# A change to a kernel

A Trainium2 kernel in raw Bass. Each change is traced through the code before it is run; then its result is given, and at the end why.

## The inputs

The reference program's inputs, by name, type and shape:

~~~text
x: float32 [1, 2048, 256]
ctx_2048: float32 [1, 1601, 512]
mask_S_fk1: float32 [2048]
mask_S_fk0: float32 [2048]
L0_xattn_Wq: float32 [256, 1024]
L0_xattn_Wk: float32 [512, 1024]
L0_xattn_Wv: float32 [512, 1024]
L0_xattn_Wo: float32 [1024, 256]
L0_xattn_bo: float32 [256]
L0_xattn_token_indices_A: int32 [2]
L0_xattn_token_indices_B: int32 [2]
L1_xattn_wq: float32 [256, 256]
L1_xattn_wk: float32 [512, 64]
L1_xattn_wv: float32 [512, 64]
L1_xattn_wo: float32 [256, 256]
L1_xattn_norm_w: float32 [256]
L2_xattn_Wq: float32 [256, 1024]
L2_xattn_Wk: float32 [512, 1024]
L2_xattn_Wv: float32 [512, 1024]
L2_xattn_Wo: float32 [1024, 256]
L2_xattn_bo: float32 [256]
L2_xattn_token_indices_A: int32 [2]
L2_xattn_token_indices_B: int32 [2]
L3_xattn_Wq: float32 [256, 1024]
L3_xattn_Wk: float32 [512, 1024]
L3_xattn_Wv: float32 [512, 1024]
L3_xattn_Wo: float32 [1024, 256]
L3_xattn_bo: float32 [256]
L3_xattn_token_indices_A: int32 [2]
L3_xattn_token_indices_B: int32 [2]
~~~

## The kernel

This version passes the check below. Parts that the changes do not touch are left out, as marked.

~~~python
from contextlib import ExitStack
import numpy as np
import concourse.bass as bass
from concourse import mybir
from concourse.alu_op_type import AluOpType as ALU
F32 = mybir.dt.float32
F32R = mybir.dt.float32r
I32 = mybir.dt.int32
ACT = mybir.ActivationFunctionType
AX = mybir.AxisListType
P128 = 128
BIG, HEADS, D = 3, 16, 64
GROUPS, D1 = 4, 16
ROUNDS = HEADS // GROUPS
NQ, NK, C, CC = 2048, 1601, 256, 512
PAIRS = HEADS // 2
QT, KT = NQ // P128, -(-NK // P128)
KREST = NK - (KT - 1) * P128
KP = NK + 1
KCH = [(0, 402), (402, 400), (802, 400), (1202, 400)]
JQ = NQ // 512
CT, CCT = C // P128, CC // P128
SUNITS = QT * len(KCH)
# ... lines 24 to 27 left out
QD = 32
# ... lines 29 to 39 left out
def rows_of(t):
    return KREST if t == KT - 1 else P128
# ... lines 42 to 82 left out
def ring_order():
    out = []
    for l in range(BIG):
        first = l * HEADS
        for q in range(QITEMS):
            out += [("s", first, i) for i in q_tiles(q)]
            if q == ROW_ITEM:
                out.append(("m", first, 0))
        for h in range(HEADS):
            for g in range(STEPS):
                for u in range(len(units(h, g))):
                    if takes_row(h, g, u):
                        out.append(("m", first + h + 1, 0))
                    if o_item(h, g, u) is not None:
                        out.append(("o", l * PAIRS + (h - 3) // 2, o_item(h, g, u)))
                    ahead, tiles = s_tiles(h, g, u)
                    out += [("s", first + h + ahead, i) for i in tiles]
                if takes_sums(h, g):
                    out.append(("z", first + h - 1, 0))
# ... lines 102 to 105 left out
RING_AT = {k: i for i, k in enumerate(RING)}
# ... lines 107 to 110 left out
def before_order():
    out = [("x", i, 0) for i in range(QT // 2)] + [("c", t, 0) for t in range(KT)]
    out += [("k", m, c) for m in range(2) for c in range(4)] + [("g", i, 0) for i in range(4)]
    for qd in range(QUADS):
        out += [("v", qd, t) for t in range(KT)]
        out += [("k", 2 + 4 * qd + i, c) for i in range(4) for c in range(4)]
    return out
def group_order():
    out = [("q", 0, j) for j in range(JQ)] + [("s", 0, i) for i in range(SUNITS)] + [("m", 0, 0)]
    for h in range(HEADS):
        for g in range(STEPS):
            for u in range(len(units(h, g))):
                if takes_row(h, g, u):
                    out.append(("m", h + 1, 0))
                if group_o_item(h, g, u) is not None:
                    out.append(("o", h // GROUPS - 1, group_o_item(h, g, u)))
                if group_q_item(h, g, u) is not None:
                    out.append(("q", h // GROUPS + 1, group_q_item(h, g, u)))
                ahead, tiles = s_tiles(h, g, u)
                out += [("s", h + ahead, i) for i in tiles]
            if takes_sums(h, g):
                out.append(("z", h - 1, 0))
    return out + [("z", HEADS - 1, 0)] + [("o", ROUNDS - 1, i) for i in range(8)]
GRING = group_order()
GRING_AT = {k: i for i, k in enumerate(GRING)}
# ... lines 136 to 139 left out
BEFORE = before_order()
BEFORE_AT = {k: i for i, k in enumerate(BEFORE)}
def attention_layers(nc, a):
    with ExitStack() as ctx:
        base = 16512
        def at(name, shape, offset, dt=F32):
            return nc.alloc_sbuf_tensor_at(name, shape, dt, offset=offset)
        def sem(name):
            return ctx.enter_context(nc.semaphore(name))
# ... lines 149 to 154 left out
        mpart = [at(f"mpart{b}", [128, QT, len(KCH)], o + 1536 + 256 * b) for b in range(2)]
# ... lines 156 to 182 left out
        P = at("P", [128, NP, JQ, 512], o)
# ... lines 184 to 186 left out
        PG = [at(f"PG{i}", [128, 512], o + 2048 * i) for i in range(NP * JQ)]
# ... lines 188 to 190 left out
        acc = [at(f"acc{b}", [128, JQ, 512], o + 8192 * b) for b in range(2)]
        wqh = at("wqh", [128, PAIRS, CT, 128], o, F32R)
        wql = at("wql", [128, PAIRS, CT, 128], o + 8192, F32R)
        xq = at("xq", [128, CT, NQ], o)
        o += 16384
        staging = [o + 4096 * i for i in range(5)] + staging
        stq = [at(f"stq{i}", [128, 2, 512], b, F32R) for i, b in enumerate(staging)]
        stw = [at(f"stw{i}", [128, 512], b) for i, b in enumerate(staging)]
        On = at("On", [128, NQ], o)
        o += 8192
        Oraw = at("Oraw", [128, 2, 512], o)
        Zs = at("Zs", [128, 512], o + 4096)
        R4 = at("R4", [128, 512], o + 6144)
        Z2 = at("Z2", [128, 2, 512], o + 4096)
        R = at("R", [128, 2, 512], o + 8192)
        o += 12288
        wo = [at(f"wo{b}", [128, C], o + 1024 * b) for b in range(2)]
        o += 2048
        o = main
        ch = at("ch", [128, CCT, KP], o, F32R)
        o += 25632
        cl = at("cl", [128, CCT, KP], o, F32R)
        o += 25632
        skh = [at(f"skh{b}", [128, KP], o + 12864 * b, F32R) for b in range(2)]
        skl = [at(f"skl{b}", [128, KP], o + 12864 * b + 6432, F32R) for b in range(2)]
        o += 2 * 12864
        wq_raw = [at(f"wq_raw{b}", [128, CT, 128], o + 1024 * b) for b in range(2)]
        wqs_h = [at(f"wqs_h{b}", [128, CT, 128], o + 2048 + 1024 * b, F32R) for b in range(2)]
        wqs_l = [at(f"wqs_l{b}", [128, CT, 128], o + 4096 + 1024 * b, F32R) for b in range(2)]
        o += 6144
        x_land = [at(f"x_land{i}", [128, QT // 2, C], o + 8192 * i) for i in range(2)]
        vt = at("vt", [128, KP], o)
        o += 16384
        c_land = at("c_land", [128, KT, CC], o)
        key, hit, hit2 = (at(n, [NROWS, KP], o + 6432 * i) for i, n in enumerate(("key", "hit", "hit2")))
        ext = at("ext", [NROWS, KP], o + 3 * 6432, F32R)
        o += 26624
        wv_raw = [at(f"wv_raw{b}", [128, CCT, 128], o + 2048 * b) for b in range(2)]
        wvh = at("wvh", [128, CCT, 4, 128], o + 4096, F32R)
        wvl = at("wvl", [128, CCT, 4, 128], o + 4096 + 8192, F32R)
        o += 4096 + 16384
        sv = at("sv", [128, 4, KT, 128], o)
        msk = at("msk", [2, NQ], o)
        bias_h = at("bias_h", [2, NQ], o + 8192, F32R)
        bias_l = at("bias_l", [2, NQ], o + 16384, F32R)
        o += 26624
        wk_raw = [at(f"wk_raw{b}", [128, CCT, 128], o + 2048 * b) for b in range(2)]
        wkh = [at(f"wkh{b}", [128, CCT, 128], o + 4096 + 2048 * b, F32R) for b in range(2)]
        wkl = [at(f"wkl{b}", [128, CCT, 128], o + 8192 + 2048 * b, F32R) for b in range(2)]
        o += 12288
        KG = [KS[1], KX[0], KS[0], KX[1]]
        GQ = [QX[0], QX[1], QS[2]]
        Q4hi, Q4lo = QS[0], QS[1]
        dK = dram("k_parts", (BIG * PAIRS, 2, 2, D, KP))
        dKG = dram("gk_parts", (2, 128, KP))
        dV = dram("v_tiles", (BIG * PAIRS, 128, KT, 128))
        dWq = dram("wq_parts", (BIG, 2, 128, PAIRS, CT, 128))
        dQ = dram("q_parts", (BIG * PAIRS, 2, 128, NQ))
        dExt = dram("key_rows", (BIG, NROWS, KP))
        dBias = dram("bias_rows", (2, 2, NQ))
        def bank(name):
            return ctx.enter_context(nc.psum_tensor(name, [128, 512], F32))
        ST = [bank(f"ST{i}") for i in range(3)]
        SS = [bank(f"SS{i}") for i in range(3)]
        OA, OB = bank("OA"), bank("OB")
        OAB = [OA, OB]
        PB = ST + SS + [OA, OB]
        GS = SS + [OB]
        GB = [ST[0], ST[1], OA, OB]
        d_xin, d_cin, d_msk, d_tok, d_key = sem("d_xin"), sem("d_cin"), sem("d_msk"), sem("d_tok"), sem("d_key")
        d_small = sem("d_small")
        d_wk = [sem(f"d_wk{b}") for b in range(2)]
        d_wv = [sem(f"d_wv{b}") for b in range(2)]
        d_wqr = [sem(f"d_wqr{b}") for b in range(2)]
        d_wqo = [sem(f"d_wqo{b}") for b in range(2)]
        d_k = [sem(f"d_k{b}") for b in range(2)]
        d_sv, d_bias, d_ext = sem("d_sv"), sem("d_bias"), sem("d_ext")
        pool_set, pool_sv, pool_vg = sem("pool_set"), sem("pool_sv"), sem("pool_vg")
        pe_set, act_set, dve_cl = sem("pe_set"), sem("act_set"), sem("dve_cl")
        act_wk, dve_wk = sem("act_wk"), sem("dve_wk")
# ... lines 271 to 276 stand in the diff
        d_wq, d_wo, d_m = sem("d_wq"), [sem(f"d_wo{b}") for b in range(2)], sem("d_m")
        d_s = [sem(f"d_s{b}") for b in range(3)]
        d_x = [sem(f"d_x{b}") for b in range(2)]
        d_v = [sem(f"d_v{b}") for b in range(2)]
        d_q = [sem(f"d_q{i}") for i in range(NSTG)]
        act_xh, dve_xl = sem("act_xh"), sem("dve_xl")
        pe_q, act_qh, act_qw, pool_ql = sem("pe_q"), sem("act_qh"), sem("act_qw"), sem("pool_ql")
        pe_s, pe_m, pe_o, pe_z = sem("pe_s"), sem("pe_m"), sem("pe_o"), sem("pe_z")
        dve_ss, act_z = sem("dve_ss"), sem("act_z")
        dve_m = sem("dve_m")
        pe_st, act_p, pe_pv = sem("pe_st"), sem("act_p"), sem("pe_pv")
        dve_a, pool_a = sem("dve_a"), sem("pool_a")
        act_o, dve_r, d_r, pool_on = sem("act_o"), sem("dve_r"), sem("d_r"), sem("pool_on")
        pe_out, dve_out, d_out = sem("pe_out"), sem("dve_out"), sem("d_out")
        gd_k, gd_wq, gd_wo = sem("gd_k"), sem("gd_wq"), sem("gd_wo")
        act_sq, pe_sq, dve_var = sem("act_sq"), sem("pe_sq"), sem("dve_var")
        dve_inv, act_rms, g_xq = sem("dve_inv"), sem("act_rms"), sem("g_xq")
        pool_ones, dve_sel = sem("pool_ones"), sem("dve_sel")
        gpe_q, gact_q, gpe_o = sem("gpe_q"), sem("gact_q"), sem("gpe_o")
        gd_q, gd_m = [sem(f"gd_q{b}") for b in range(3)], sem("gd_m")
        gpe_s, gdve_ss = sem("gpe_s"), sem("gdve_ss")
        gdve_m, gpe_m = sem("gdve_m"), sem("gpe_m")
        gpe_st, gact_p, gpe_pv = sem("gpe_st"), sem("gact_p"), sem("gpe_pv")
        gact_o, gpe_z = sem("gact_o"), sem("gpe_z")
        gact_z, gdve_r = sem("gact_z"), sem("gdve_r")
        gpool_on = sem("gpool_on")
        def wait(eng, s, value):
            if value > 0:
                eng.wait_ge(s, value)
        def wait_bank(eng, at):
            if at < len(PB):
                return
            kind, n, c = BEFORE[at - len(PB)]
            if kind == "x":
                eng.wait_ge(act_set, n + 1)
            elif kind == "c":
                eng.wait_ge(dve_cl, n + 1 if n < KT - 1 else KT + 1)
            elif kind == "g":
                eng.wait_ge(act_g, n + 1)
            elif kind == "v":
                eng.wait_ge(act_v, n * KT + c + 1)
            elif n == 1:
                eng.wait_ge(act_k, 4 * n + c + 1)
            else:
                eng.wait_ge(dve_k, 4 * (n if n == 0 else n - 1) + c + 1)
        def wait_ring(eng, at):
            if at < len(SS):
                return
            kind, n, i = RING[at - len(SS)]
            if kind == "z":
                eng.wait_ge(act_z, z_banks(n) + i + 1)
            else:
                eng.wait_ge(dve_ss, DVE_AT[kind, n, i])
        def wait_group_ring(eng, at):
            if at < len(GS):
                return
            kind, n, i = GRING[at - len(GS)]
            if kind == "z":
                eng.wait_ge(gact_z, n + 1)
            else:
                eng.wait_ge(gdve_ss, GDVE_AT[kind, n, i])
        def wait_group_q(eng, rnd):
            for h in range(GROUPS * rnd, GROUPS * rnd + GROUPS):
                eng.wait_ge(gd_q[h % 3], 64 * (h // 3 + 1))
        def wait_added(eng, H, t):
            if t == 0:
                t = 1
            wait(eng, dve_a, added_by(dve_tiles, H, t))
            wait(eng, pool_a, added_by(pool_tiles, H, t))
        def added_by(tiles, H, t):
            mine = tiles(H % HEADS)
            return adds_before(tiles, H) + 2 * (mine.index(t) + 1) if t in mine else 0
        def k_stored(m):
            return 32 + 64 * (m // 2) if m % 2 == 0 else 64 * (m // 2)
        def slot(H, t):
            return (KT * (H % HEADS) + t) % NP
        def s_loaded(H):
            return sum(16 * (7 if i % HEADS == 0 else 4) for i in range(H % 3, H + 1, 3))
        def r_spread(H):
            return 128 * (H + 1 - (H + 1) // HEADS)
# ... lines 357 to 360 left out
        def _(sp):
# ... lines 362 to 368 left out
            sp.dma_start(c_land[0:KREST, KT - 1, :], a["ctx"][1536:NK, :]).then_inc(d_cin, 16)
# ... lines 370 to 423 left out
            for qd in range(QUADS):
                if qd < BIG:
                    sp.wait_ge(dve_ext, qd + 1)
                    sp.dma_start(dExt[qd, 0:4, :], words(ext[1:NROWS, :])).then_inc(d_ext, 16)
                    sp.dma_start(dExt[qd, 4:5, :], words(ext[0:1, :])).then_inc(d_ext, 16)
                sp.wait_ge(act_v, KT * (qd + 1))
                for w in range(4):
                    sp.dma_start(dV[4 * qd + w, :, :, :], sv[:, w, :, :]).then_inc(d_sv, 16)
                for i in range(4):
                    store_k(2 + 4 * qd + i)
                    next_wk(2 + 4 * qd + i)
                    u, n = 4 * qd + 4 + i, 4 * qd + i
# ... lines 436 to 481 left out
            def spread(H):
                sp.wait_ge(dve_r, z_banks(H) + 1)
                wait(sp, pool_on, 4 * H)
                for j in range(JQ):
                    for half in range(2):
                        r = 64 * (j % 2) + 32 * half
# ... lines 488 to 561 left out
            def stack(to, hi, lo, order, done):
                for i, r in enumerate(order):
                    rows = QD if i < 3 else D1
                    src = (hi, lo)[r]
                    sp.dma_start(words(to[i * QD:i * QD + rows, :]), src[0:rows, :]).then_inc(done, 16)
            def group_q(h):
# ... lines 568 to 570 left out
                q = slice(g * QD, g * QD + QD)
# ... lines 572 to 576 left out
            def group_layer():
# ... lines 578 to 581 left out
                for g in range(GROUPS):
                    k = slice(g * QD, g * QD + QD)
# ... lines 584 to 631 left out
        def _(gp):
# ... lines 633 to 640 left out
            gp.memset(sv[64:128, :, KT - 1, :], 0.0).then_inc(pool_sv, 1)
            gp.wait_ge(pool_sv, 1)
            gp.wait_ge(act_g, 4)
            gp.memset(Vg[:, :, :].rearrange("p t (g d) -> p (t g) d", g=GROUPS)[:, :, D1:QD], 1.0).then_inc(pool_vg, 1)
            def divide(H, j):
                c, r, e = j // 2, slice(64 * (j % 2), 64 * (j % 2) + 64), H % 2
                if H % HEADS == HEADS - 1:
                    gp.wait_ge(dve_r, z_banks(H) + c + 1)
                else:
                    gp.wait_ge(d_r, r_spread(H))
                gp.wait_ge(act_o, 2 * H + c + 1)
                wait(gp, pe_o, 8 * (H // 2))
                wait(gp, pool_on, 4 * H + j)
                gp.tensor_tensor(On[64 * e:64 * e + 64, j * 512:(j + 1) * 512], Oraw[r, c, :], R[r, c, :], ALU.mult)\
                    .then_inc(pool_on, 1)
            def head(H):
                first = adds_before(pool_tiles, H)
                for t in range(3, KT):
                    k = rows_of(t)
                    if H % HEADS > 0 and t in (7, 8, 9, 10):
                        gp.wait_ge(pool_a, first + 2 * min(t - 3, len(pool_tiles(H % HEADS))))
                        divide(H - 1, t - 7)
                        gp.wait_ge(pool_on, 4 * H - 3 + t - 7)
                    if t not in pool_tiles(H % HEADS):
                        continue
                    for c in range(2):
                        q = slice(2 * c, 2 * c + 2)
                        out = acc[H % 2][0:k, q, :]
                        gp.wait_ge(act_p, HU * H + JQ * t + 2 * c + 2)
                        if t == 3:
                            gp.wait_ge(dve_a, added_by(dve_tiles, H, 2) - 1 + c)
                        else:
                            gp.wait_ge(pool_a, first + 2 * (t - 4) + c + 1)
                        gp.tensor_tensor(out, out, P[0:k, slot(H, t), q, :], ALU.add).then_inc(pool_a, 1)
            def group_divide(h):
                g = h % GROUPS
                gp.wait_ge(gdve_r, h + 1)
                if g == 0 and h > 0:
                    gp.wait_ge(gpe_o, 8 * (h // GROUPS))
                for j in range(JQ):
                    q = slice(j * QD, j * QD + QD)
                    gp.tensor_tensor(On[g * QD:g * QD + QD, j * 512:(j + 1) * 512], Oraw[q, h % 2, :], R[q, h % 2, :],
                                     ALU.mult).then_inc(gpool_on, 1)
            def group_layer():
                gp.wait_ge(pe_st, HU * HEADS)
                gp.wait_ge(pool_on, 4 * HEADS)
                for k in KG:
                    gp.memset(words(k[3 * QD:4 * QD, :]), 1.0).then_inc(pool_ones, 1)
                for h in range(HEADS):
                    group_divide(h)
            for l in range(BIG):
                for n in range(QITEMS * l, QITEMS * (l + 1)):
                    i = n % QITEMS % NSTG
                    gp.wait_ge(act_qw, n + 1)
                    gp.tensor_tensor(stq[i][:, 0, :], stw[i][:, :], stq[i][:, 1, :], ALU.subtract)\
                        .then_inc(pool_ql, 1)
                for h in range(HEADS):
                    head(l * HEADS + h)
                for j in range(JQ):
                    divide(l * HEADS + HEADS - 1, j)
                if l == 0:
                    group_layer()
        @block.tensor
        def _(pe):
            pe.wait_ge(pool_set, 4)
            pe.wait_ge(d_xin, 32)
            for i in range(QT // 2):
                at = BEFORE_AT["x", i, 0]
                wait_bank(pe, at)
                for k in range(4):
                    t, ct = 2 * i + k // 2, k % 2
                    last = pe.transpose(PB[at % 8][:, k * 128:(k + 1) * 128],
                                        x_land[t // 8][:, t % 8, ct * 128:(ct + 1) * 128], ident[:, :])
                last.then_inc(pe_set, 1)
            pe.wait_ge(d_cin, 64)
            for t in range(KT):
                at, k = BEFORE_AT["c", t, 0], rows_of(t)
                wait_bank(pe, at)
                for ct in range(CCT):
                    last = pe.transpose(PB[at % 8][:, ct * 128:ct * 128 + k],
# ... lines 721 to 739 stand in the diff
                wait_bank(pe, at)
                for t in range(4 * i, min(4 * i + 4, KT)):
                    k, c = rows_of(t), (t - 4 * i) * 128
                    last = pe.transpose(PB[at % 8][0:k, c:c + 128], vt[:, t * 128:t * 128 + k], ident[:, :])
# ... lines 744 to 760 stand in the diff
                    pe.wait_ge(d_s[H % 3], s_loaded(H))
                wait_ring(pe, at)
                qt, (o, w) = i // len(KCH), KCH[i % len(KCH)]
                pe.matmul(SS[at % 3][:, 0:w], QS[H % 3][0:SROWS, qt * 128:(qt + 1) * 128], KS[H % 3][0:SROWS, o:o + w],
                          start=True, stop=True).then_inc(pe_s, 1)
            def transpose_max(H):
                at = RING_AT["m", H, 0]
                pe.wait_ge(dve_m, H + 1)
                wait_ring(pe, at)
                pe.transpose(SS[at % 3][0:QT, 0:128], negm[:, :], ident[:, :]).then_inc(pe_m, 1)
            def scores(H, t, j):
                n, k = HU * H + JQ * t + j, rows_of(t)
                if t == 0 and j == 0:
                    pe.wait_ge(d_x[H % 2], 48 * (H // 2 + 1))
                    pe.wait_ge(d_m, 16 * (H + 1))
                u = n % (HU * HEADS)
                if u < 3:
                    pe.wait_ge(act_qw, QITEMS * (H // HEADS) + max(i for i in range(QITEMS) if i % 3 == n % 3) + 1)
                wait(pe, act_p, n - 2)
                bank, q = ST[n % 3][0:k, :], slice(j * 512, (j + 1) * 512)
                pe.matmul(bank, KX[H % 2][:, t * 128:t * 128 + k], QX[H % 2][:, q], start=True, stop=False)
                pe.matmul(bank, KS[H % 3][0:MXROW + 1, t * 128:t * 128 + k], QS[H % 3][0:MXROW + 1, q],
                          start=False, stop=True).then_inc(pe_st, 1)
            def values(H, t):
                k, e, n = rows_of(t), H % 2, H // 2
                if t == 0:
                    pe.wait_ge(d_v[n % 2], 16 * (n // 2 + 1))
                    wait(pe, act_o, 2 * H)
                for j in range(JQ):
                    r = 64 * (j % 2)
                    last = pe.matmul(OAB[j // 2][r:r + 64, :], Vp[n % 2][0:k, t, 64 * e:64 * e + 64],
                                     P[0:k, slot(H, t), j, :], start=t == 0, stop=t == KT - 1)
                last.then_inc(pe_pv, 1)
            def sums(H):
                at = RING_AT["z", H, 0]
                wait_added(pe, H, KT - 1)
                wait_ring(pe, at)
                for j in range(JQ):
                    last = pe.matmul(SS[at % 3][32 * j:32 * j + 32, :], ones[:, 0:32], acc[H % 2][:, j, :],
                                     start=True, stop=True)
                last.then_inc(pe_z, 1)
            def last_sums(H):
                own = range(KT - 2, KT)
                wait_added(pe, H, own[0] - 1)
                for c in range(2):
                    at = RING_AT["z", H, c]
                    wait_ring(pe, at)
                    for e in range(2):
                        bank, j = SS[at % 3][64 * e:64 * e + 64, :], 2 * c + e
                        pe.matmul(bank, ones[:, 0:64], acc[H % 2][:, j, :], start=True, stop=False)
                        for t in own:
                            k = rows_of(t)
                            last = pe.matmul(bank, ones[0:k, 0:64], P[0:k, slot(H, t), j, :],
                                             start=False, stop=t == KT - 1)
                    last.then_inc(pe_z, 1)
            def output(n, i):
                at, ct, j = RING_AT["o", n, i], i % CT, i // CT
                if i == 0:
                    pe.wait_ge(d_wo[n % 2], 16 * (n // 2 + 1))
                if ct == 0:
                    pe.wait_ge(pool_on, 4 * (2 * n + 1) + j + 1)
                wait_ring(pe, at)
                pe.matmul(SS[at % 3][:, :], wo[n % 2][:, ct * 128:(ct + 1) * 128], On[:, j * 512:(j + 1) * 512],
                          start=True, stop=True).then_inc(pe_o, 1)
            def q_phase(l):
                H0 = l * HEADS
                wait(pe, act_p, HU * H0)
                pe.wait_ge(d_wq, 32 * (l + 1))
                for q in range(QITEMS):
                    n, p, j = QITEMS * l + q, q // JQ, slice(q % JQ * 512, q % JQ * 512 + 512)
                    if p == 0:
                        pe.wait_ge(dve_xl, JQ * l + q + 1)
                    if q >= 3:
                        pe.wait_ge(act_qw, n - 2)
                    if l == 0 and q < 4:
                        for b in (q,) if q < 3 else range(3, 8):
                            wait_bank(pe, 8 + max(i for i in range(len(BEFORE)) if i % 8 == b))
                    bank = ST[q % 3][:, :]
                    for ct in range(CT):
                        pe.matmul(bank, wqh[:, p, ct, :], xh[:, ct, j], start=ct == 0, stop=False)
                        pe.matmul(bank, wqh[:, p, ct, :], xl[:, ct, j], start=False, stop=False)
                        last = pe.matmul(bank, wql[:, p, ct, :], xh[:, ct, j], start=False, stop=ct == CT - 1)
                        if ct == CT - 1:
                            last.then_inc(pe_q, 1)
                        tiles = q_tiles(q)
                        for i in tiles[len(tiles) * ct // CT:len(tiles) * (ct + 1) // CT]:
# ... lines 847 to 852 left out
            def head(l, h):
                H = l * HEADS + h
                for g in range(STEPS):
                    for u, (on, t, j) in enumerate(units(h, g)):
# ... lines 857 to 874 left out
            def group_project(rnd, j):
# ... lines 876 to 880 left out
                for ct in range(CT):
                    last = pe.matmul(GS[at % 4][:, :], gwq[:, ct, :], xq[:, ct, j * 512:(j + 1) * 512],
                                     start=ct == 0, stop=ct == CT - 1)
                last.then_inc(gpe_q, 1)
            def group_s(h, i):
# ... lines 886 to 889 left out
                qt, (o, w) = i // len(KCH), KCH[i % len(KCH)]
# ... lines 891 to 897 left out
            def group_scores(h, t, j):
                n, k = HU * h + JQ * t + j, rows_of(t)
# ... lines 900 to 904 left out
            def group_values(h, t):
                k, g = rows_of(t), h % GROUPS
                if t == 0:
                    wait(pe, gact_o, h)
                for j in range(JQ):
                    last = pe.matmul(OA[j * QD:j * QD + QD, :], Vg[0:k, t, g * QD:g * QD + QD],
                                     PG[slot(h, t) * JQ + j][0:k, :], start=t == 0, stop=t == KT - 1)
                last.then_inc(gpe_pv, 1)
# ... lines 913 to 917 left out
            def group_output(rnd, i):
                at, ct, j = GRING_AT["o", rnd, i], i % CT, i // CT
                if i == 0:
                    pe.wait_ge(gd_wo, 16 * (rnd + 1))
                if ct == 0:
                    pe.wait_ge(gpool_on, 4 * GROUPS * rnd + 4 * (GROUPS - 1) + j + 1)
                wait_group_ring(pe, at)
                pe.matmul(GS[at % 4][:, :], gwo[:, ct * 128:(ct + 1) * 128], On[:, j * 512:(j + 1) * 512],
                          start=True, stop=True).then_inc(gpe_o, 1)
            def group_head(h):
                for g in range(STEPS):
                    for u, (on, t, j) in enumerate(units(h, g)):
# ... lines 930 to 944 left out
            def group_layer():
                pe.wait_ge(act_p, HU * HEADS)
                pe.wait_ge(act_o, 2 * HEADS)
                for j in range(JQ):
                    pe.wait_ge(act_sq, j + 1)
                    for ct in range(CT):
                        last = pe.matmul(GB[j][:, :], ones[:, :], PG[2 * j + ct][:, :], start=ct == 0, stop=ct == CT - 1)
                    last.then_inc(pe_sq, 1)
# ... lines 953 to 978 left out
            for t in range(QT):
                if t >= 3:
                    pe.wait_ge(dve_out, t - 2)
                for ct in range(CT):
                    last = pe.transpose(ST[t % 3][:, ct * 128:(ct + 1) * 128], xacc[:, ct, t * 128:(t + 1) * 128],
                                        ident[:, :])
                last.then_inc(pe_out, 1)
        @block.scalar
        def _(act):
# ... lines 988 to 992 left out
            def split_x(l, j):
                if l == 0 and j == 0:
                    act.wait_ge(d_ext, 32 * BIG)
                q = slice(j * 512, j * 512 + 512)
                copy(xh[:, :, q], xacc[:, :, q]).then_inc(act_xh, 1)
            for i in range(QT // 2):
                act.wait_ge(pe_set, i + 1)
                copy(xacc[:, :, 2 * i * 128:(2 * i + 2) * 128].rearrange("p c (t q) -> p c t q", t=2),
                     PB[BEFORE_AT["x", i, 0] % 8][:, :].rearrange("p (t c q) -> p c t q", t=2, c=2)).then_inc(act_set, 1)
            for t in range(KT):
                bank, k = PB[BEFORE_AT["c", t, 0] % 8][:, :].rearrange("p (c k) -> p c k", c=CCT), rows_of(t)
                act.wait_ge(pe_set, QT // 2 + t + 1)
                copy(ch[:, :, t * 128:t * 128 + k], bank[:, :, 0:k]).then_inc(act_set, 1)
            copy(ch[:, :, NK:KP], bank[:, :, KREST - 1:KREST]).then_inc(act_set, 1)
            def split_wk(m):
                act.wait_ge(d_wk[m % 2], 16 * (m // 2 + 1))
                wait(act, pe_k, 4 * (m - 1))
                copy(wkh[m % 2][:, :, :], wk_raw[m % 2][:, :, :]).then_inc(act_wk, 1)
            def split_wv(u):
                act.wait_ge(d_wv[u % 2], 16 * (u // 2 + 1))
                wait(act, pe_v, KT * (u // 4))
                copy(wvh[:, :, u % 4, :], wv_raw[u % 2][:, :, :]).then_inc(act_wv, 1)
# ... lines 1015 to 1018 left out
            def take_k(m):
                for c, (o, w) in enumerate(KCH):
                    act.wait_ge(pe_k, 4 * m + c + 1)
                    bank = PB[BEFORE_AT["k", m, c] % 8]
                    if m == 1:
                        copy(vt[:, o:o + w], bank[:, 0:w]).then_inc(act_k, 1)
                    else:
                        if c == 0 and m >= 2:
                            wait(act, d_k[m % 2], k_stored(m - 2))
                        copy(skh[m % 2][:, o:o + w], bank[:, 0:w]).then_inc(act_k, 1)
# ... lines 1029 to 1036 left out
            for i in range(4):
                act.wait_ge(pe_g, i + 1)
                c = min(4, KT - 4 * i)
                k = rows_of(4 * i + c - 1)
                copy(Vg[0:k, 4 * i:4 * i + c, :], PB[BEFORE_AT["g", i, 0] % 8][0:k, 0:c * 128]
                     .rearrange("k (t d) -> k t d", t=c)).then_inc(act_g, 1)
            act.wait_ge(pool_sv, 1)
            for qd in range(QUADS):
                wait(act, d_sv, 64 * qd)
                for t in range(KT):
                    k = rows_of(t)
                    act.wait_ge(pe_v, KT * qd + t + 1)
                    copy(sv[0:k, :, t, :], PB[BEFORE_AT["v", qd, t] % 8][0:k, :].rearrange("k (w d) -> k w d", w=4))\
                        .then_inc(act_v, 1)
                for i in range(4):
                    m, u, n = 2 + 4 * qd + i, 4 * qd + 4 + i, 4 * qd + i
# ... lines 1053 to 1058 left out
                    if qd == QUADS - 1:
                        split_x(0, i)
            def exps(H, t):
# ... lines 1062 to 1069 left out
                for j in range(JQ):
                    n, k = HU * H + JQ * t + j, rows_of(t)
# ... lines 1072 to 1140 left out
            def group_exps(h, t, j):
                n, k, at = HU * h + JQ * t + j, rows_of(t), KT * h + t
# ... lines 1143 to 1146 left out
            def group_head(h):
                for g in range(STEPS):
                    if takes_sums(h, g - 1):
                        group_take_z(h - 1)
                    for u, (on, t, j) in enumerate(units(h, g)):
# ... lines 1152 to 1155 left out
            def group_layer():
                act.wait_ge(pe_pv, KT * HEADS)
                act.wait_ge(pe_z, z_banks(HEADS))
                for j in range(JQ):
                    act.wait_ge(dve_ss, DVE_AT["o", PAIRS - 1, 2 * j + 1])
                    for ct in range(CT):
                        last = act.activation(PG[2 * j + ct][:, :], xacc[:, ct, j * 512:(j + 1) * 512], ACT.Square)
                    last.then_inc(act_sq, 1)
                for j in range(JQ):
                    q = slice(j * 512, (j + 1) * 512)
# ... lines 1166 to 1182 left out
        def _(dve):
# ... lines 1184 to 1191 left out
            for t in range(KT):
                bank, k = PB[BEFORE_AT["c", t, 0] % 8][:, :].rearrange("p (c k) -> p c k", c=CCT), rows_of(t)
                dve.wait_ge(act_set, QT // 2 + t + 1 + (t == KT - 1))
                q = slice(t * 128, t * 128 + k)
                dve.tensor_tensor(cl[:, :, q], bank[:, :, 0:k], ch[:, :, q], ALU.subtract).then_inc(dve_cl, 1)
            dve.tensor_tensor(cl[:, :, NK:KP], bank[:, :, KREST - 1:KREST], ch[:, :, NK:KP], ALU.subtract)\
                .then_inc(dve_cl, 1)
            def split_wk(m):
                dve.wait_ge(act_wk, m + 1)
                dve.tensor_tensor(wkl[m % 2][:, :, :], wk_raw[m % 2][:, :, :], wkh[m % 2][:, :, :], ALU.subtract)\
                    .then_inc(dve_wk, 1)
            def split_wv(u):
                dve.wait_ge(act_wv, u + 1)
                dve.tensor_tensor(wvl[:, :, u % 4, :], wv_raw[u % 2][:, :, :], wvh[:, :, u % 4, :], ALU.subtract)\
# ... lines 1206 to 1210 left out
            def take_k(m):
                for c, (o, w) in enumerate(KCH):
                    dve.wait_ge(act_k, 4 * m + c + 1)
                    bank = PB[BEFORE_AT["k", m, c] % 8]
                    dve.tensor_tensor(skl[m % 2][:, o:o + w], bank[:, 0:w], skh[m % 2][:, o:o + w], ALU.subtract)\
                        .then_inc(dve_k, 1)
            def key_rows(l):
                if l == 0:
# ... lines 1219 to 1224 left out
                    dve.tensor_scalar(tok_add[:, :, :], tok[:, :, :], 0.0, float(NK), ALU.is_lt, ALU.mult).then_inc(dve_tok, 1)
# ... lines 1226 to 1253 left out
            def split_x(l, j):
                q = slice(j * 512, j * 512 + 512)
                dve.wait_ge(act_xh, JQ * l + j + 1)
                dve.tensor_tensor(xl[:, :, q], xacc[:, :, q], xh[:, :, q], ALU.subtract).then_inc(dve_xl, 1)
            for qd in range(QUADS):
                if qd < BIG:
                    key_rows(qd)
                for i in range(4):
                    m, u, n = 2 + 4 * qd + i, 4 * qd + 4 + i, 4 * qd + i
# ... lines 1263 to 1268 left out
                    if qd == QUADS - 1:
                        split_x(0, i)
            def s_max(H, i):
                dve.wait_ge(pe_s, SUNITS * H + i + 1)
                w, c = KCH[i % len(KCH)][1], i % len(KCH)
                dve.tensor_reduce(mpart[H % 2][:, i // len(KCH), c:c + 1], SS[RING_AT["s", H, i] % 3][:, 0:w],
# ... lines 1275 to 1283 left out
            def add(H, t):
                k = rows_of(t)
                for c in range(2):
                    q = slice(2 * c, 2 * c + 2)
# ... lines 1288 to 1306 left out
            def add_output(n, i):
                dve.wait_ge(pe_o, 8 * n + i + 1)
                x, bank = xacc[:, i % CT, i // CT * 512:i // CT * 512 + 512], SS[RING_AT["o", n, i] % 3]
                if n % PAIRS == 0:
                    dve.wait_ge(d_small, 16 * (BIG + 1))
                    dve.scalar_tensor_tensor(x, bank[:, :], bo[:, n // PAIRS, i % CT:i % CT + 1], x, ALU.add, ALU.add)\
                        .then_inc(dve_ss, 1)
                else:
                    dve.tensor_tensor(x, bank[:, :], x, ALU.add).then_inc(dve_ss, 1)
# ... lines 1316 to 1355 left out
            def group_lo(rnd, j):
                q = slice(j * 512, (j + 1) * 512)
                dve.wait_ge(gact_q, 4 * rnd + j + 1)
                dve.tensor_tensor(Q4lo[:, q], GS[GRING_AT["q", rnd, j] % 4][:, :], Q4hi[:, q], ALU.subtract).then_inc(gdve_ss, 1)
            def group_s_max(h, i):
                w, c = KCH[i % len(KCH)][1], i % len(KCH)
                dve.wait_ge(gpe_s, h * SUNITS + i + 1)
                dve.tensor_reduce(mpart[h % 2][:, i // len(KCH), c:c + 1], GS[GRING_AT["s", h, i] % 4][:, 0:w],
# ... lines 1364 to 1376 left out
            def group_add(rnd, i):
                ct, j = i % CT, i // CT
                dve.wait_ge(gpe_o, 8 * rnd + i + 1)
                x = xacc[:, ct, j * 512:(j + 1) * 512]
# ... lines 1381 to 1397 left out
            def group_layer():
# ... lines 1399 to 1402 left out
                def scaled(j):
                    q = slice(j * 512, (j + 1) * 512)
                    dve.wait_ge(act_rms, j + 1)
                    for ct in range(CT):
                        last = dve.scalar_tensor_tensor(xq[:, ct, q], xacc[:, ct, q], nw[:, ct:ct + 1], On[:, q],
                                                        ALU.mult, ALU.mult)
                    last.then_inc(g_xq, 1)
                for j in range(JQ):
                    q = slice(j * 512, (j + 1) * 512)
# ... lines 1412 to 1441 left out
def kernel(**inp):
# ... lines 1443 to 1452 left out
    for l, k in enumerate(big):
# ... lines 1454 to 1476 left out
    arrays = {
# ... lines 1478 to 1480 left out
        "wq": columns(wq, CT), "wk": columns(wk, CCT), "wv": columns(wv, CCT),
# ... lines 1482 to 1487 left out
        "key": np.tile(np.minimum(np.arange(KP), NK - 1).astype(f), (NROWS, 1)),
# ... lines 1489 to 1496 left out
~~~

## The check

Each version is built for the chip and then run in the instruction-level simulator with its race detector on. The run must end, and the outputs must be finite and agree with the reference within bounds. A version can fail by a data race, a semaphore race, a deadlock, NaN or inf, wrong values, a read of memory that it has not written, or a refusal by the build. The simulator fills memory that was never written with NaN and refuses most reads of bytes that still belong to an earlier tile.

## Change 1, to the kernel above

~~~diff
--- before.py
+++ after.py
@@ -271,6 +271,7 @@
         act_wv, dve_wv = sem("act_wv"), sem("dve_wv")
         act_wq, dve_wq = sem("act_wq"), sem("dve_wq")
         pe_k, act_k, dve_k = sem("pe_k"), sem("act_k"), sem("dve_k")
+        pe_half = sem("pe_half")
         pe_g, act_g = sem("pe_g"), sem("act_g")
         pe_v, act_v = sem("pe_v"), sem("act_v")
         dve_bias, dve_tok, dve_ext = sem("dve_bias"), sem("dve_tok"), sem("dve_ext")
@@ -721,19 +722,32 @@
                                         c_land[0:k, t, ct * 128:(ct + 1) * 128], ident[0:k, 0:k])
                 last.then_inc(pe_set, 1)
             pe.wait_ge(dve_cl, KT + 1)
-            def project_k(m):
+            def in_halves(fours, banks, terms, done):
+                for half in range(2):
+                    for two in range(2):
+                        if half == 1:
+                            pe.wait_ge(pe_half, 4 * fours + 2 * two + 2)
+                        for i in range(len(terms[0])):
+                            for n in (2 * two, 2 * two + 1):
+                                r = slice(64 * ((n + half) % 2), 64 * ((n + half) % 2) + 64)
+                                w, x = terms[n][i]
+                                last = pe.matmul(banks[n], w[r, :], x[r, :], start=half == 0 and i == 0,
+                                                 stop=half == 1 and i + 1 == len(terms[0]))
+                                if i + 1 == len(terms[0]):
+                                    last.then_inc(done if half == 1 else pe_half, 1)
+            def project_k(m, fours):
                 pe.wait_ge(dve_wk, m + 1)
+                b, banks, terms = m % 2, [], []
                 for c, (o, w) in enumerate(KCH):
-                    at, b, k = BEFORE_AT["k", m, c], m % 2, slice(o, o + w)
+                    at, k = BEFORE_AT["k", m, c], slice(o, o + w)
                     wait_bank(pe, at)
-                    bank = PB[at % 8][:, 0:w]
-                    for ct in range(CCT):
-                        pe.matmul(bank, wkh[b][:, ct, :], ch[:, ct, k], start=ct == 0, stop=False)
-                        pe.matmul(bank, wkh[b][:, ct, :], cl[:, ct, k], start=False, stop=False)
-                        last = pe.matmul(bank, wkl[b][:, ct, :], ch[:, ct, k], start=False, stop=ct == CCT - 1)
-                    last.then_inc(pe_k, 1)
+                    banks.append(PB[at % 8][:, 0:w])
+                    terms.append([(x, y) for ct in range(CCT) for x, y in (
+                        (wkh[b][:, ct, :], ch[:, ct, k]), (wkh[b][:, ct, :], cl[:, ct, k]),
+                        (wkl[b][:, ct, :], ch[:, ct, k]))])
+                in_halves(fours, banks, terms, pe_k)
             for m in range(2):
-                project_k(m)
+                project_k(m, m)
             pe.wait_ge(act_k, 8)
             for i in range(4):
                 at = BEFORE_AT["g", i, 0]
@@ -744,17 +758,26 @@
                 last.then_inc(pe_g, 1)
             for qd in range(QUADS):
                 pe.wait_ge(dve_wv, 4 * qd + 4)
-                for t in range(KT):
-                    at, k = BEFORE_AT["v", qd, t], slice(t * 128, t * 128 + rows_of(t))
-                    wait_bank(pe, at)
-                    bank = PB[at % 8][0:rows_of(t), :]
-                    for ct in range(CCT):
-                        pe.matmul(bank, ch[:, ct, k], wvh[:, ct, :, :], start=ct == 0, stop=False)
-                        pe.matmul(bank, ch[:, ct, k], wvl[:, ct, :, :], start=False, stop=False)
-                        last = pe.matmul(bank, cl[:, ct, k], wvh[:, ct, :, :], start=False, stop=ct == CCT - 1)
-                    last.then_inc(pe_v, 1)
+                for v in range(KT // 4):
+                    banks, terms = [], []
+                    for t in range(4 * v, 4 * v + 4):
+                        at, k = BEFORE_AT["v", qd, t], slice(t * 128, t * 128 + 128)
+                        wait_bank(pe, at)
+                        banks.append(PB[at % 8][:, :])
+                        terms.append([(x, y) for ct in range(CCT) for x, y in (
+                            (ch[:, ct, k], wvh[:, ct, :, :]), (ch[:, ct, k], wvl[:, ct, :, :]),
+                            (cl[:, ct, k], wvh[:, ct, :, :]))])
+                    in_halves(2 + 7 * qd + v, banks, terms, pe_v)
+                at, k = BEFORE_AT["v", qd, KT - 1], slice((KT - 1) * 128, NK)
+                wait_bank(pe, at)
+                bank = PB[at % 8][0:KREST, :]
+                for ct in range(CCT):
+                    pe.matmul(bank, ch[:, ct, k], wvh[:, ct, :, :], start=ct == 0, stop=False)
+                    pe.matmul(bank, ch[:, ct, k], wvl[:, ct, :, :], start=False, stop=False)
+                    last = pe.matmul(bank, cl[:, ct, k], wvh[:, ct, :, :], start=False, stop=ct == CCT - 1)
+                last.then_inc(pe_v, 1)
                 for i in range(4):
-                    project_k(2 + 4 * qd + i)
+                    project_k(2 + 4 * qd + i, 5 + 7 * qd + i)
             def s_tile(H, i):
                 at = RING_AT["s", H, i]
                 if i == 0:
~~~

### Trace

1. The hunks in order.
- Hunk 1 adds one semaphore, `pe_half`.
- Hunk 2 adds `in_halves(fours, banks, terms, done)`, which splits each 128-row contraction into rows 0:64 and 64:128 over four PSUM banks. It waits on and increments `pe_half`. `project_k` gains `fours`, waits for its four banks first, then calls `in_halves` with `pe_k`.
- Hunk 3 does the V projection in three groups of four tiles through `in_halves` with `pe_v`. Tile KT-1 keeps the old 128-row form. `project_k` there gets `5 + 7 * qd + i`.

2. Hunk 1: is there room for one more semaphore? The printed `sem(...)` calls come to roughly 110 to 120 with the `d_q` list, and only a few lines near them are left out. The Trainium skill gives 256 on the core, of which some are reserved, and the new name fits. Only the tensor engine increments it and only the tensor engine waits on it.

3. Which rows does each pass take? `r = slice(64 * ((n + half) % 2), ...)`.
- Half 0: n=0 takes 0:64, n=1 takes 64:128, n=2 takes 0:64, n=3 takes 64:128.
- Half 1: 64:128, 0:64, 64:128, 0:64.
- Each n gets both halves once. `w[r, :]` and `x[r, :]` use the same r, so the stationary and moving rows match.
- There are CCT=4 column tiles times 3 products, so `len(terms[0])` is 12. Each bank receives 24 matmuls, the sum of the old 12 full ones.

4. Are the operands legal? Both start at partition 0 or 64 with 64 rows, the output is `PB[at % 8][:, 0:w]` or `[:, :]` at partition 0, and w is at most 512, one bank. Row positions 0 and 64 are among the starts the Trainium skill allows. For V, `x = wvh[:, ct, :, :]` is [128,4,128] and `x[r, :]` gives two indices to three dimensions. NumPy-like indexing keeps the last one whole, giving [64,4,128], 512 elements as before. The stationary is `ch[:, ct, k]`, 128 columns. The dtype stays F32R, and no separate weight load is written.

5. Do the start and stop flags hold? `start=half == 0 and i == 0` is true once per bank, and the output covers all 128 partitions, so that matmul clears the bits of the whole bank and sets them for its columns. The other 23 accumulate. Groups n=0 and n=1 are open together but lie in different banks, so neither clears the other's bits. `stop` is true at half 1, i=11 only. The sums are complete when `done` rises.

6. Can two row tiles write one bank at once? This is the warned hazard: different row tiles in one bank collide, and queue order alone does not prevent it. In half 0 bank n=0 is written only from rows 0:64; in half 1 only from 64:128. Between them stands `pe.wait_ge(pe_half, 4 * fours + 2 * two + 2)`. For fours=0, half 0 raises `pe_half` to 1 (n=0), 2 (n=1), 3 (n=2), 4 (n=3). Half 1 waits for 2 before n=0,1 and 4 before n=2,3. The increments sit on the last matmul of each n, so value 2 covers all 24 matmuls of banks 0 and 1.

7. Could value 2 be met by the wrong matmuls, say n=0 and n=2 with n=1 still running? By then n=2 and n=3 have been issued, and they occupy the same row groups as n=0 and n=1. The tensor engine page says matmuls end in program order, with row-tiled traces included. So n=1's increment comes before n=2's, and 2 means n=0 and n=1. The remaining risk is only a detector that orders row tiles more weakly than that.

8. Does `fours` count the calls without gaps? The first two calls give 0, 1. For qd=0, V gives 2, 3, 4 and K gives 5, 6, 7, 8. For qd=1, V begins at 2+7=9. With QUADS covering 24 pairs in fours there are six quads; qd=5 has V at 37, 38, 39 and K at 40 to 43. Each call adds exactly 4, so before call f the value is 4f. A wait neither passes on old counts nor asks for more than the issued half 0 supplies.

9. Does waiting for four banks before any matmul make a cycle? `wait_bank` at ring place at looks at place at-8. The x and c entries fill 0 to 20.
- K0 takes 21 to 24 and waits for 13 to 16, c tiles 5 to 8. K1 takes 25 to 28 and waits for c tiles 9 to 12.
- g takes 29 to 32. V tiles 0 to 3 take 33 to 36 and wait for 25 to 28, K1, through `act_k`.
- V 4 to 7 wait for g; V 8 to 11, at 41 to 44, wait for V 0 to 3. V 12, at 45, waits for V 4 at 37.
- K2, at 46 to 49, waits for V 5 to 8; K3 at 50 to 53 waits for V 9 to 12; K4 waits for K2.
- In quad 1, V starts at 62 and waits for 54 to 57, which is K4.

Every group of four looks back only to places already issued in full, since at+3-8 is below at. No wait falls inside its own group.

10. Do those consumers need something the tensor engine now withholds? The K evacuations wait on `pe_k` for their own chunk and on earlier stores. The V evacuations wait on `act_v`'s matching `pe_v` and on `d_sv`, for stores of the preceding quad. `split_wk(m)` waits for `pe_k` 4(m-1), the end of projection m-2; `split_wv(u)` for KT * (u//4), an earlier quad's end. None names a count beyond work already issued. Some placing lines of these calls are left out, but the waits before the groups, `dve_wk` and `dve_wv`, keep their values and positions.

11. Do `pe_k` and `pe_v` still mean what readers expect? At half 1, i=11, the order is n=0, n=1, then n=2, n=3, so `pe_k` rises chunk by chunk. ACT's `pe_k >= 4 * m + c + 1` thus names chunk c, and that bank has no later write. ACT may read bank 0 while n=2 and n=3 run, in other banks. V adds 4+4+4+1=13=KT per quad, matching `KT * qd + t + 1`.

12. Are weights overwritten early? ACT rewrites `wkh[m % 2]` after `pe_k >= 4 * (m - 1)`. That value is the last half-1 increment of m-2, after all its half-0 reads in matmul order. `wvh` is freed by `pe_v` at KT per quad, raised by tile 12, the last reader. Both hold.

13. V tile ranges: KT=13, KT//4=3, so t runs 0 to 11, all 128 rows. Tile 12 uses `slice(1536, 1601)`, KREST=65, the old loop unchanged. Its 128-row matmuls write a bank cleared through `wait_bank`, apart from the four just written: place 45 is bank 5, the group 41 to 44 banks 1 to 4. The next in-halves group, 46 to 49, takes banks 6, 7, 0, 1. Bank 1 was V 8's, guarded by `act_v` through place 41.

14. Weighing: no fault was found. The riskiest access is the half-1 write from the other row tile into a bank still being summed, closed by `pe.wait_ge(pe_half, 4 * fours + 2 * two + 2)` with the increment on each bank's last half-0 matmul. The residual doubts are the detector's view of row-tile completion order and partial indexing of a 3-D pattern. The forecast is a pass.

Verdict before the run: it passes the check (chance of passing: 86 in 100).

### Result

The version passed the check. It also gave the right result on a Trainium2 chip.

## Why change 1 passed

A near version failed with a data race:

~~~text
PsumBankConflict: PSUM bank conflict (core 0): PE WRITE(OA) and the earlier PE WRITE(OA) both use PSUM bank 6, partitions 0-31, and nothing orders them: the earlier instruction is PE instruction #86 and engine PE is only synchronized with PE instructions through #84. PSUM collision: two Tensor Engine matmuls from different row tiles (stationary operands at SBUF partitions 64 and 0, tiling mode 64x128) write the same PSUM bank quadrant (partitions 0-127 and 0-127) without ordering. The PE array runs different row tiles of one tiling mode concurrently; on trn2 this is NRT error 1004 (PSUM_COLLISION) at 4 or more fp32 columns per matmul and silently wrong sums at 1-2 columns.
[cut]
~~~

From that version to this one (the hunks that bear on the fault; 2 others are left out):

~~~diff
--- before.py
+++ after.py
@@ -272,4 +272,5 @@
         act_wq, dve_wq = sem("act_wq"), sem("dve_wq")
         pe_k, act_k, dve_k = sem("pe_k"), sem("act_k"), sem("dve_k")
+        pe_half = sem("pe_half")
         pe_g, act_g = sem("pe_g"), sem("act_g")
         pe_v, act_v = sem("pe_v"), sem("act_v")
@@ -722,30 +723,30 @@
                 last.then_inc(pe_set, 1)
             pe.wait_ge(dve_cl, KT + 1)
-            def in_halves(banks, terms, done):
-                for i in range(len(terms[0])):
-                    for turn in range(2):
-                        for half in range(2):
-                            bank = half if turn == 0 else 1 - half
-                            r, (w, x) = slice(64 * half, 64 * half + 64), terms[bank][i]
-                            last = pe.matmul(banks[bank], w[r, :], x[r, :], start=i == 0 and turn == 0,
-                                             stop=i + 1 == len(terms[0]) and turn == 1)
-                            if i + 1 == len(terms[0]) and turn == 1:
-                                last.then_inc(done, 1)
-            def project_k(m):
-                b = m % 2
+            def in_halves(fours, banks, terms, done):
+                for half in range(2):
+                    for two in range(2):
+                        if half == 1:
+                            pe.wait_ge(pe_half, 4 * fours + 2 * two + 2)
+                        for i in range(len(terms[0])):
+                            for n in (2 * two, 2 * two + 1):
+                                r = slice(64 * ((n + half) % 2), 64 * ((n + half) % 2) + 64)
+                                w, x = terms[n][i]
+                                last = pe.matmul(banks[n], w[r, :], x[r, :], start=half == 0 and i == 0,
+                                                 stop=half == 1 and i + 1 == len(terms[0]))
+                                if i + 1 == len(terms[0]):
+                                    last.then_inc(done if half == 1 else pe_half, 1)
+            def project_k(m, fours):
                 pe.wait_ge(dve_wk, m + 1)
-                for c in range(0, len(KCH), 2):
-                    banks, terms = [], []
-                    for o, w in KCH[c:c + 2]:
-                        k = slice(o, o + w)
-                        at = BEFORE_AT["k", m, c + len(banks)]
-                        wait_bank(pe, at)
-                        banks.append(PB[at % 8][:, 0:w])
-                        terms.append([(x, y) for ct in range(CCT) for x, y in (
-                            (wkh[b][:, ct, :], ch[:, ct, k]), (wkh[b][:, ct, :], cl[:, ct, k]),
-                            (wkl[b][:, ct, :], ch[:, ct, k]))])
-                    in_halves(banks, terms, pe_k)
+                b, banks, terms = m % 2, [], []
+                for c, (o, w) in enumerate(KCH):
+                    at, k = BEFORE_AT["k", m, c], slice(o, o + w)
+                    wait_bank(pe, at)
+                    banks.append(PB[at % 8][:, 0:w])
+                    terms.append([(x, y) for ct in range(CCT) for x, y in (
+                        (wkh[b][:, ct, :], ch[:, ct, k]), (wkh[b][:, ct, :], cl[:, ct, k]),
+                        (wkl[b][:, ct, :], ch[:, ct, k]))])
+                in_halves(fours, banks, terms, pe_k)
             for m in range(2):
-                project_k(m)
+                project_k(m, m)
             pe.wait_ge(act_k, 8)
             for i in range(4):
~~~

The delicate place is the swap of row halves. In half 0, bank n=0 is summed from rows 0:64; in half 1, from rows 64:128, so a second row tile writes a bank still being accumulated. The PSUM page warns that different row tiles must not write one bank at once and leaves the ordering to software.

What keeps it right is `pe.wait_ge(pe_half, 4 * fours + 2 * two + 2)`, fed by `last.then_inc(done if half == 1 else pe_half, 1)` on each bank's twelfth half-0 matmul. Within a half, each bank has one row tile.

The near version had no such wait. With `bank = half if turn == 0 else 1 - half` it wrote bank 1 from rows 64:128 and, in the next matmul, from rows 0:64. Its message names bank 6, OA, and stationaries at partitions 64 and 0. The first projection's chunk 1 sits at place 22, and 22 % 8 = 6. Eight times 4 plus 13 times 4 transposes make 84, matching "synchronized with PE instructions through #84". The earlier #86 is then likely the second projection matmul (bank 1, rows 64:128), and the unordered one its successor; the message does not number that one.

Working on four banks leaves two banks' half-0 matmuls to run while the first two drain.

The trace in hindsight. The forecast was right. Steps 6 to 8 decided it: the row-tile hazard, the wait that closes it, and the count of 4 per call. Recounted: 12 half-0 matmuls per bank, 24 for two banks; calls 0 to 43; places 21 to 24 for the first projection.

Step 7's doubt, a detector that orders row tiles more weakly, is settled for this version: the simulator accepted a count of 2 as covering n=0 and n=1. The chip run separately gave the right result. Step 4's doubt about `x[r, :]` on a three-dimensional operand is settled by the build. Step 2 leaned on the unprinted `NSTG` (107 other semaphores are printed), and step 8 inferred `QUADS` as six.

To carry over. When a contraction is split into row tiles of one tiling mode that accumulate into one PSUM bank, check that a semaphore wait that covers the first row tile's last matmul into that bank, or an explicit drain, stands before the other row tile's first write. Queue order alone did not satisfy the checker.
